# Rebalanced attention pipeline: step-slot placement of projection, augmentation and output stages, matmul orders, and division in the normalisation

A Trainium2 kernel in Tile, reviewed for correctness before it was run.

## The reference

~~~python
import numpy as np
import jax
import jax.numpy as jnp
def _softmax(x, axis=-1):
    return jax.nn.softmax(x, axis=axis)
def _gelu(x):
    return jax.nn.gelu(x, approximate=True)
def _silu(x):
    return jax.nn.silu(x)
def _sigmoid(x):
    return jax.nn.sigmoid(x)
def _layernorm(x, axis=-1, eps=1e-05):
    m = jnp.mean(x, axis=axis, keepdims=True)
    v = jnp.var(x, axis=axis, keepdims=True)
    return (x - m) / jnp.sqrt(v + eps)
def _scatter_add(tgt, idx, src, axis=0):
    return tgt.at[idx].add(src)
def _segment_sum(src, seg, n):
    return jax.ops.segment_sum(src, seg, n)
kernel_name = 'mk_seq_postln_d1_jaxref_r4_981e43'
def setup_inputs(seed: int=0):
    np.random.seed(seed)
    _w = jnp.asarray
    def _L0_attn_setup():
        import jax, jax.numpy as jnp
        import numpy as np
        import math
        N_HEAD = 16
        def _causal_attn(q, k, v):
            d_k = q.shape[-1]
            s = jnp.einsum('bhqd,bhkd->bhqk', q, k) / math.sqrt(d_k)
            L, S = (q.shape[-2], k.shape[-2])
            mask = jnp.tril(jnp.ones((L, S), dtype=bool))
            s = jnp.where(mask, s, -jnp.inf)
            a = jax.nn.softmax(s, axis=-1)
            return jnp.einsum('bhqk,bhkd->bhqd', a, v)
        key = jax.random.key(seed)
        ks = jax.random.split(key, 8)
        B, T, C = (2, 512, 256)
        scale = 0.02
        return {'x': jax.random.normal(ks[0], (B, T, C), dtype=jnp.float32), 'W_attn': jax.random.normal(ks[1], (C, 2 * C), dtype=jnp.float32) * scale, 'b_attn': jnp.zeros((2 * C,), dtype=jnp.float32), 'W_k2': jax.random.normal(ks[2], (C, C), dtype=jnp.float32) * scale, 'b_k2': jnp.zeros((C,), dtype=jnp.float32), 'W_proj': jax.random.normal(ks[3], (C, C), dtype=jnp.float32) * scale, 'b_proj': jnp.zeros((C,), dtype=jnp.float32)}
    _L0_attn_in = _L0_attn_setup()
    def _L0_ffn_setup():
        import jax, jax.numpy as jnp
        import numpy as np
        NUM_EXPERTS = 8
        HIDDEN = 256
        INTER = 256
        BATCH = 2
        SEQ = 256
        TOP_K = 2
        SWIGLU_ALPHA = 1.702
        LIMIT = 7.0
        def _grouped_mm(x, w, expert_ids):
            onehot = jax.nn.one_hot(expert_ids, w.shape[0], dtype=x.dtype)
            y_all = jnp.einsum('tk,ekn->etn', x, w)
            return jnp.einsum('te,etn->tn', onehot, y_all)
        def _gpt_oss_swiglu(x):
            gate = jnp.minimum(x[..., ::2], LIMIT)
            up = jnp.clip(x[..., 1::2], -LIMIT, LIMIT)
            glu = gate * jax.nn.sigmoid(gate * SWIGLU_ALPHA)
            return (up + 1.0) * glu
        key = jax.random.key(seed)
        ks = jax.random.split(key, 7)
        hidden_states = jax.random.normal(ks[0], (BATCH, SEQ, HIDDEN), jnp.float32)
        router_indices = jax.random.randint(ks[1], (BATCH * SEQ, TOP_K), 0, NUM_EXPERTS)
        routing_weights = jax.nn.softmax(jax.random.normal(ks[2], (BATCH * SEQ, NUM_EXPERTS), jnp.float32), axis=-1)
        scale = 0.02
        gate_up_proj = jax.random.normal(ks[3], (NUM_EXPERTS, HIDDEN, 2 * INTER), jnp.float32) * scale
        gate_up_proj_bias = jax.random.normal(ks[4], (NUM_EXPERTS, 2 * INTER), jnp.float32) * scale
        down_proj = jax.random.normal(ks[5], (NUM_EXPERTS, INTER, HIDDEN), jnp.float32) * scale
        down_proj_bias = jax.random.normal(ks[6], (NUM_EXPERTS, HIDDEN), jnp.float32) * scale
        return {'hidden_states': hidden_states, 'router_indices': router_indices, 'routing_weights': routing_weights, 'gate_up_proj': gate_up_proj, 'gate_up_proj_bias': gate_up_proj_bias, 'down_proj': down_proj, 'down_proj_bias': down_proj_bias}
    _L0_ffn_in = _L0_ffn_setup()
    _d = {'L0_attn_x': _L0_attn_in['x'], 'L0_attn_W_attn': _L0_attn_in['W_attn'], 'L0_attn_b_attn': _L0_attn_in['b_attn'], 'L0_attn_W_k2': _L0_attn_in['W_k2'], 'L0_attn_b_k2': _L0_attn_in['b_k2'], 'L0_attn_W_proj': _L0_attn_in['W_proj'], 'L0_attn_b_proj': _L0_attn_in['b_proj'], 'L0_ffn_router_indices': _L0_ffn_in['router_indices'], 'L0_ffn_routing_weights': _L0_ffn_in['routing_weights'], 'L0_ffn_gate_up_proj': _L0_ffn_in['gate_up_proj'], 'L0_ffn_gate_up_proj_bias': _L0_ffn_in['gate_up_proj_bias'], 'L0_ffn_down_proj': _L0_ffn_in['down_proj'], 'L0_ffn_down_proj_bias': _L0_ffn_in['down_proj_bias']}
    _x0 = _d['L0_attn_x']
    _d['L0_attn_x'] = jax.random.normal(jax.random.fold_in(jax.random.key(seed), 1), (32, 512, 256), dtype=_x0.dtype)
    del _x0
    return _d
def reference(L0_attn_x, L0_attn_W_attn, L0_attn_b_attn, L0_attn_W_k2, L0_attn_b_k2, L0_attn_W_proj, L0_attn_b_proj, L0_ffn_router_indices, L0_ffn_routing_weights, L0_ffn_gate_up_proj, L0_ffn_gate_up_proj_bias, L0_ffn_down_proj, L0_ffn_down_proj_bias):
    def _L0_attn_ref(x, W_attn, b_attn, W_k2, b_k2, W_proj, b_proj):
        import jax, jax.numpy as jnp
        import numpy as np
        import math
        N_HEAD = 16
        def _causal_attn(q, k, v):
            d_k = q.shape[-1]
            s = jnp.einsum('bhqd,bhkd->bhqk', q, k) / math.sqrt(d_k)
            L, S = (q.shape[-2], k.shape[-2])
            mask = jnp.tril(jnp.ones((L, S), dtype=bool))
            s = jnp.where(mask, s, -jnp.inf)
            a = jax.nn.softmax(s, axis=-1)
            return jnp.einsum('bhqk,bhkd->bhqd', a, v)
        B, T, C = x.shape
        H = N_HEAD
        d = C // H
        qk = x @ W_attn + b_attn
        q, k = (qk[..., :C], qk[..., C:])
        q = q.reshape(B, T, H, d).transpose(0, 2, 1, 3)
        k = k.reshape(B, T, H, d).transpose(0, 2, 1, 3)
        v = x.reshape(B, T, H, d).transpose(0, 2, 1, 3)
        y = _causal_attn(q, k, v)
        e = v[:, :, 1:, :] - y[:, :, :-1, :]
        k2 = (x[:, :-1] @ W_k2 + b_k2).reshape(B, T - 1, H, d).transpose(0, 2, 1, 3)
        q2 = q[:, :, 1:, :]
        y2 = _causal_attn(q2, k2, e)
        y2 = jnp.concatenate([jnp.zeros_like(y2[:, :, :1, :]), y2], axis=2)
        def proj(t):
            return t.transpose(0, 2, 1, 3).reshape(B, T, C) @ W_proj + b_proj
        return proj(y) + proj(y2)
    def _L0_ffn_ref(hidden_states, router_indices, routing_weights, gate_up_proj, gate_up_proj_bias, down_proj, down_proj_bias):
        import jax, jax.numpy as jnp
        import numpy as np
        NUM_EXPERTS = 8
        HIDDEN = 256
        INTER = 256
        BATCH = 2
        SEQ = 256
        TOP_K = 2
        SWIGLU_ALPHA = 1.702
        LIMIT = 7.0
        def _grouped_mm(x, w, expert_ids):
            onehot = jax.nn.one_hot(expert_ids, w.shape[0], dtype=x.dtype)
            y_all = jnp.einsum('tk,ekn->etn', x, w)
            return jnp.einsum('te,etn->tn', onehot, y_all)
        def _gpt_oss_swiglu(x):
            gate = jnp.minimum(x[..., ::2], LIMIT)
            up = jnp.clip(x[..., 1::2], -LIMIT, LIMIT)
            glu = gate * jax.nn.sigmoid(gate * SWIGLU_ALPHA)
            return (up + 1.0) * glu
        B = hidden_states.shape[0]
        H = hidden_states.shape[-1]
        x = hidden_states.reshape(-1, H)
        M = x.shape[0]
        top_k = router_indices.shape[1]
        num_experts = gate_up_proj.shape[0]
        topk_weights = jnp.take_along_axis(routing_weights, router_indices, axis=1)
        flat_experts = router_indices.reshape(-1)
        sort_idx = jnp.argsort(flat_experts)
        sorted_pos = sort_idx // top_k
        expert_sorted = flat_experts[sort_idx]
        grouped = x[sorted_pos]
        gate_up = _grouped_mm(grouped, gate_up_proj, expert_sorted)
        gate_up = gate_up + gate_up_proj_bias[expert_sorted]
        inter = _gpt_oss_swiglu(gate_up)
        down = _grouped_mm(inter, down_proj, expert_sorted)
        down = down + down_proj_bias[expert_sorted]
        down = down * topk_weights.reshape(-1)[sort_idx][:, None]
        out = jnp.zeros((M, H), x.dtype).at[sorted_pos].add(down)
        return out.reshape(B, -1, H)
    x = L0_attn_x
    x = _layernorm(x + _L0_attn_ref(x, L0_attn_W_attn, L0_attn_b_attn, L0_attn_W_k2, L0_attn_b_k2, L0_attn_W_proj, L0_attn_b_proj), axis=-1)
    x = _layernorm(x + _L0_ffn_ref(x, L0_ffn_router_indices, L0_ffn_routing_weights, L0_ffn_gate_up_proj, L0_ffn_gate_up_proj_bias, L0_ffn_down_proj, L0_ffn_down_proj_bias), axis=-1)
    return x
_drawn_inputs = setup_inputs
def setup_inputs(seed=0):
    import zlib
    import numpy as np
    out = dict(_drawn_inputs(seed))
    spreads = {'L0_attn_b_attn': (0.0, 0.8), 'L0_attn_b_k2': (0.0, 2.0), 'L0_attn_b_proj': (0.0, 0.1)}
    factors = {'L0_attn_W_attn': 8.0,
     'L0_attn_W_k2': 8.0,
     'L0_ffn_routing_weights': 8.0,
     'L0_ffn_gate_up_proj': 8.0,
     'L0_ffn_gate_up_proj_bias': 29.498,
     'L0_ffn_down_proj': 8.0,
     'L0_ffn_down_proj_bias': 200.0}
    for name, (base, spread) in spreads.items():
        noise = np.random.default_rng([zlib.crc32(name.encode()), seed]).standard_normal(out[name].shape)
        drawn = base * np.exp(spread * noise) if base else spread * noise
        out[name] = jnp.asarray(drawn.astype(out[name].dtype))
    for name, factor in factors.items():
        out[name] = (out[name] * factor).astype(out[name].dtype)
    return out
~~~

## The kernel before

This version passed the check below.

~~~python
from contextlib import ExitStack
import concourse.bass as bass
import concourse.tile as tile
from concourse import mybir
from concourse.masks import make_identity
from concourse._compat import with_exitstack
F32 = mybir.dt.float32
BF16 = mybir.dt.bfloat16
I32 = mybir.dt.int32
AF = mybir.ActivationFunctionType
ALU = mybir.AluOpType
AX = mybir.AxisListType
P = 128
HD = 16
HS = 32
GH = 4
NH2 = 2
EPS = 1e-5
NEG = -3.0e38
ALPHA = 1.702
LIMIT = 7.0
@with_exitstack
def block_kernel(
    ctx: ExitStack,
    tc: tile.TileContext,
    x: bass.AP,
    xT: bass.AP,
    w_qkk2: bass.AP,
    b_qkk2: bass.AP,
    w_proj: bass.AP,
    b_proj: bass.AP,
    idx: bass.AP,
    rw: bass.AP,
    w_gu: bass.AP,
    b_gu: bass.AP,
    w_dn: bass.AP,
    b_dn: bass.AP,
    out: bass.AP,
):
    nc = tc.nc
    B, T, C = x.shape
    NB = T // P
    NC = C // P
    NG = C // (GH * HD)
    E = w_gu.shape[0]
    NF = w_gu.shape[3] // P
    M = idx.shape[0]
    assert M == T, "the experts' tokens are those of the first sequence"
    ctx.enter_context(tc.manual_schedule(engines={mybir.EngineType.PE}))
    const = ctx.enter_context(tc.tile_pool(name="const", bufs=1))
    seq = ctx.enter_context(tc.tile_pool(name="seq", bufs=2))
    grp = ctx.enter_context(tc.tile_pool(name="grp", bufs=3))
    work = ctx.enter_context(tc.tile_pool(name="work", bufs=2))
    small = ctx.enter_context(tc.tile_pool(name="small", bufs=4))
    psum = ctx.enter_context(tc.tile_pool(name="psum", bufs=4, space=bass.MemoryType.PSUM))
    def bank2(name):
        return psum.tile([P, 2, T], F32, tag="ps", name=name)
    wq_sb = const.tile([P, 3, NC, C], F32, name="wq_sb")
    for m in range(3):
        for c in range(NC):
            nc.sync.dma_start(
                wq_sb[:, m, c].rearrange("p (h d) -> p h d", d=HD),
                w_qkk2[m, c * P : (c + 1) * P].rearrange("p (h s) -> p h s", s=HS)[:, :, 0:HD],
            )
    bq_sb = const.tile([P, 3, NG], F32, name="bq_sb")
    nc.sync.dma_start(bq_sb, b_qkk2)
    bp_qk = const.tile([P, 3, NG // 2], F32, name="bp_qk")
    for h in range(2 * GH):
        nc.sync.dma_start(
            bp_qk[HD * h : HD * (h + 1)],
            b_qkk2[HS * (h % GH) : HS * (h % GH) + HD, :, h // GH :: 2],
        )
    q_t = [const.tile([P, T], F32, name=f"q_t{i}") for i in range(4)]
    kk_t = [const.tile([P, 2, T], F32, name=f"kk_t{i}") for i in range(6)]
    wp_sb = const.tile([P, NC, C], F32, name="wp_sb")
    nc.scalar.dma_start(wp_sb, w_proj.rearrange("(c p) f -> p c f", p=P))
    bp_sb = const.tile([P, C], F32, name="bp_sb")
    nc.scalar.dma_start(bp_sb, b_proj.broadcast_to([P, C]))
    bp2 = const.tile([P, C], F32, name="bp2")
    nc.vector.tensor_add(bp2, bp_sb, bp_sb)
    ident = const.tile([P, P], F32, name="ident")
    make_identity(nc, ident)
    mhalf = const.tile([P, NB], F32, name="mhalf")
    nc.gpsimd.memset(mhalf, -0.5)
    pick = const.tile([P, NB, P], BF16, name="pick")
    hide = const.tile([P, NB, 4, P], BF16, name="hide")
    nc.gpsimd.memset(pick, 0.0)
    nc.gpsimd.memset(hide, 0.0)
    for r in range(GH):
        rows = slice(HS * r, HS * (r + 1))
        for c in range(NB):
            nc.gpsimd.affine_select(
                pick[rows, c], pick[rows, c], pattern=[[-1, P]], compare_op=ALU.not_equal, fill=1.0,
                base=HS * c, channel_multiplier=1,
            )
            for k in range(4):
                nc.gpsimd.affine_select(
                    hide[rows, c, k], hide[rows, c, k], pattern=[[-1, P]], compare_op=ALU.is_ge, fill=NEG,
                    base=HS * c - k // 2, channel_multiplier=1,
                )
        nc.gpsimd.memset(hide[HS * r : HS * r + 1, 0, 3, 0:1], 0.0)
    v_pad = const.tile([P, NB, NG * GH, HS], F32, name="v_pad")
    e_pad = const.tile([P, NB, NG * GH, HS], F32, name="e_pad")
    for t in (v_pad, e_pad):
        nc.gpsimd.memset(t, 1.0)
    mx = [const.tile([P, NB, GH, HS], F32, name=f"mx{i}") for i in range(2)]
    for t in mx:
        nc.vector.memset(t, 0.0)
    zero = mx[0].rearrange("p n h s -> p (n h s)")
    for t in q_t:
        nc.scalar.activation(t, zero, AF.Identity, bias=bq_sb[:, 0, 0:1])
    for t in kk_t:
        for m in range(2):
            nc.scalar.activation(t[:, m], zero, AF.Identity, bias=bq_sb[:, 1 + m, 0:1])
    seqs = {}
    groups = {}
    def load(b):
        s = seqs[b] = {}
        s["xT"] = seq.tile([P, NC, T], F32, tag="xT", name=f"xT{b}")
        nc.sync.dma_start(s["xT"], xT[b].rearrange("(c p) t -> p c t", p=P))
        s["x"] = seq.tile([P, NB, C], F32, tag="x", name=f"x{b}")
        nc.sync.dma_start(s["x"], x[b].rearrange("(n p) c -> p n c", p=P))
    def load_next(b):
        s = seqs[b]
        s["xs"] = seq.tile([P, NB, C], F32, tag="xs", name=f"xs{b}")
        nc.sync.dma_start(s["xs"][:, 0 : NB - 1], x[b, 1 : T - P + 1].rearrange("(n p) c -> p n c", p=P))
        nc.sync.dma_start(s["xs"][0 : P - 1, NB - 1], x[b, T - P + 1 : T])
        nc.sync.dma_start(s["xs"][P - 1 : P, NB - 1], x[b, T - 1 : T])
    def prepare(n):
        b, g = divmod(n, NG)
        s = seqs[b]
        heads = slice(g * GH, (g + 1) * GH)
        nc.gpsimd.tensor_copy(
            v_pad[:, :, heads, 0:HD], s["x"].rearrange("p n (h d) -> p n h d", d=HD)[:, :, heads]
        )
    def project(two, m):
        b, half = divmod(two, NG // 2)
        ps = bank2(f"pj{two}_{m}")
        for c in range(NC):
            nc.tensor.matmul(
                ps[:, 0], wq_sb[:, m, c, half * P : (half + 1) * P], seqs[b]["xT"][:, c], start=(c == 0), stop=(c == NC - 1)
            )
        pk = work.tile([P, T], F32, tag=f"half{(two + m) % 2}", name=f"pk{two}_{m}", bufs=1)
        nc.scalar.activation(pk, ps[:, 0], AF.Identity, bias=bp_qk[:, m, half : half + 1])
        for k in range(2):
            n = 2 * two + k
            d = groups.setdefault(n, {})
            if m == 0:
                t = d["q"] = q_t[n % len(q_t)]
            else:
                d["kk"] = kk_t[n % len(kk_t)]
                t = d["kk"][:, m - 1]
            for h in range(GH):
                r = (GH * k + h) * HD
                nc.sync.dma_start(t[HS * h : HS * h + HD], pk[r : r + HD])
    units = [
        ([(3, 0, 1, 0)], 3, 1, (0, 1)),
        ([(2, 0, 1, 0), (0, 0, 1, 3)], 2, 1, (0, 2)),
        ([(1, 0, 2, 0)], 1, 2, (1, 3)),
        ([(3, 1, 1, 0)], 3, 1, (2, 3)),
        ([(2, 1, 1, 0), (0, 1, 1, 3)], 2, 1, (2, 4)),
    ]
    def maxima(n, u, pair):
        d = groups[n]
        parts, first, step, kinds = units[u]
        ps = bank2(f"sm{n}_{u}_{pair}")
        blocks = ps.rearrange("p h (k c) -> p h k c", c=P)
        heads = [(hh, slice(HS * (NH2 * pair + hh), HS * (NH2 * pair + hh + 1))) for hh in range(NH2)]
        for c in range(NB):
            for hh, rows in heads:
                nc.tensor.matmul(
                    blocks[:, hh, first::step, HS * c :],
                    pick[rows, c],
                    hide[rows, c, kinds[0] : kinds[1], HS * c :],
                    start=(c == 0),
                    stop=False,
                )
        for i, a, na, at in parts:
            nk = (i + 1) * P
            view = ps[:, :, at * P : at * P + na * nk].rearrange("p h (a k) -> p h a k", k=nk)
            order = [slice(i * P, nk), slice(0, i * P)] if i else [slice(0, P)]
            for keys in order:
                for hh, rows in heads:
                    nc.tensor.matmul(
                        view[:, hh, :, keys],
                        d["q"][rows, i * P : (i + 1) * P],
                        d["kk"][rows, a : a + na, keys],
                        start=False,
                        stop=(at == parts[-1][3] and keys == order[-1]),
                    )
        for i, a, na, at in parts:
            nk = (i + 1) * P
            view = ps[:, :, at * P : at * P + na * nk].rearrange("p h (a k) -> p h a k", k=nk)
            to = mx[n % 2][:, i, NH2 * pair : NH2 * (pair + 1), HD + a : HD + a + na]
            nc.vector.tensor_reduce(to, view, AX.X, ALU.max)
    def augment(n):
        d = groups[n]
        ps = bank2(f"mt{n}")
        for i in range(NB):
            nc.tensor.transpose(
                ps[:, 0, i * P : (i + 1) * P], mx[n % 2][:, i].rearrange("p h s -> p (h s)"), ident
            )
        d["qm"] = grp.tile([P, T], F32, tag="qm", name=f"qm{n}")
        nc.vector.tensor_add(d["qm"], ps[:, 0], d["q"])
    banks = [
        [(0, 2, 0), (1, 2, 2)],
        [(1, 0, 0)],
        [(1, 1, 0), (1, 3, 3)],
        [(0, 0, 0)],
        [(0, 1, 0), (0, 3, 3)],
    ]
    def scores(n, u, pair):
        parts = [p for p in banks[u] if 0 <= n - p[0] < n_all]
        if not parts:
            return
        ps = bank2(f"sc{n}_{u}_{pair}")
        pt = work.tile([P, NH2, T], F32, tag=f"pt{u}", name=f"pt{n}_{u}_{pair}")
        for a, j, at in parts:
            d = groups[n - a]
            nq = T - j * P
            d["pt", a, j, pair] = pt[:, :, at * P : at * P + nq]
            for hh in range(NH2):
                rows = slice(HS * (NH2 * pair + hh), HS * (NH2 * pair + hh + 1))
                nc.tensor.matmul(
                    ps[:, hh, at * P : at * P + nq],
                    d["kk"][rows, a, j * P : (j + 1) * P],
                    d["qm"][rows, j * P :],
                    start=True,
                    stop=True,
                )
        lo = parts[0][2] * P
        hi = parts[-1][2] * P + T - parts[-1][1] * P
        nc.scalar.activation(pt[:, :, lo:hi], ps[:, :, lo:hi], AF.Exp, scale=HD**-0.5)
        for a, j, at in parts:
            diag = pt[:, :, at * P : (at + 1) * P]
            nc.gpsimd.affine_select(
                diag, diag, pattern=[[0, NH2], [1, P]], compare_op=ALU.is_ge, fill=0.0, base=-a, channel_multiplier=-1
            )
    def values(n, a):
        b, g = divmod(n, NG)
        d = groups[n]
        vals = (v_pad, e_pad)[a]
        ps = bank2(f"av{n}_{a}")
        for j in range(NB):
            for h in range(GH):
                nc.tensor.matmul(
                    ps[HS * h : HS * (h + 1), 0, j * P :],
                    vals[:, j, g * GH + h, :],
                    d["pt", a, j, h // NH2][:, h % NH2],
                    start=(j == 0),
                    stop=(j == NB - 1),
                )
        avs = d["avs", a] = work.tile([P, T], F32, tag="avs", name=f"avs{n}_{a}")
        nc.scalar.copy(avs, ps[:, 0])
    def normalize(n, a):
        b, g = divmod(n, NG)
        d, s = groups[n], seqs[b]
        ps = bank2(f"yt{n}_{a}")
        for i in range(NB):
            nc.tensor.transpose(ps[:, 0, i * P : (i + 1) * P], d["avs", a][:, i * P : (i + 1) * P], ident)
        got = ps[:, 0].rearrange("p (n h s) -> p n h s", h=GH, s=HS)
        den = small.tile([P, NB, GH], F32, tag="den", name=f"den{n}_{a}")
        nc.vector.tensor_scalar_max(den, got[:, :, :, HD], 1e-30)
        rden = small.tile([P, NB, GH], F32, tag="rden", name=f"rden{n}_{a}")
        nc.vector.reciprocal(rden, den)
        rb = rden.unsqueeze(3).to_broadcast([P, NB, GH, HD])
        cols = slice(g * GH * HD, (g + 1) * GH * HD)
        def heads(t):
            return t[:, :, cols].rearrange("p n (h d) -> p n h d", d=HD)
        if a == 0:
            if g == 0:
                s["y"] = seq.tile([P, NB, C], F32, tag="y", name=f"y{b}")
            nc.vector.tensor_mul(heads(s["y"]), got[:, :, :, 0:HD], rb)
            nc.gpsimd.tensor_sub(e_pad[:, :, g * GH : (g + 1) * GH, 0:HD], heads(s["xs"]), heads(s["y"]))
        else:
            y2 = work.tile([P, NB, GH * HD], F32, tag="y2", name=f"y2_{n}")
            nc.vector.tensor_mul(y2.rearrange("p n (h d) -> p n h d", d=HD), got[:, :, :, 0:HD], rb)
            nc.gpsimd.tensor_add(s["y"][:, :, cols], s["y"][:, :, cols], y2)
            groups.pop(n)
    def norm(t, name):
        mv = small.tile([P, NB, 2], F32, tag="mv", name=f"mv{name}")
        for i in range(NB):
            stats = small.tile([P, nc.vector.BN_STATS_DIM], F32, tag="stats", name=f"st{name}_{i}")
            nc.vector.bn_stats(stats, t[:, i])
            nc.vector.bn_aggr(mv[:, i], stats)
        rstd = small.tile([P, NB], F32, tag="rstd", name=f"rs{name}")
        nc.gpsimd.tensor_scalar_add(rstd, mv[:, :, 1], EPS)
        nc.gpsimd.tensor_tensor(rstd, rstd, mhalf, ALU.pow)
        for i in range(NB):
            nc.vector.tensor_scalar(t[:, i], t[:, i], mv[:, i, 0:1], rstd[:, i : i + 1], ALU.subtract, ALU.mult)
    def second_norm(b, t):
        norm(t, f"b{b}")
        nc.sync.dma_start(out[b].rearrange("(n p) c -> p n c", p=P), t)
    def turn(b):
        s = seqs[b]
        s["xr"] = seq.tile([P, NB, C], F32, tag="xr", name=f"xr{b}", bufs=1)
        nc.sync.dma_start(s["xr"], x[b].rearrange("(n p) c -> p n c", p=P))
        nc.gpsimd.tensor_add(s["xr"], s["xr"], bp2.unsqueeze(1).to_broadcast([P, NB, C]))
        ysT = s["ysT"] = work.tile([P, NC, T], F32, tag="ysT", name=f"ysT{b}", bufs=1)
        ps = bank2(f"ys{b}")
        for c in range(NC):
            for i in range(NB):
                nc.tensor.transpose(ps[:, c, i * P : (i + 1) * P], s["y"][:, i, c * P : (c + 1) * P], ident)
        nc.scalar.copy(ysT, ps)
    def attended(b, half):
        s = seqs[b]
        if half == 0:
            pool = seq if b else const
            s["h"] = pool.tile([P, NB, C], F32, tag="h" if b else "h0", name=f"h{b}")
        ps = bank2(f"po{b}_{half}")
        two = slice(2 * half, 2 * half + 2)
        for i in range(2):
            for c in range(NC):
                nc.tensor.matmul(
                    ps[:, 0, i * C : (i + 1) * C],
                    s["ysT"][:, c, (2 * half + i) * P : (2 * half + i + 1) * P],
                    wp_sb[:, c],
                    start=(c == 0),
                    stop=(c == NC - 1),
                )
        nc.vector.tensor_add(
            s["h"][:, two], ps[:, 0].rearrange("p (i c) -> p i c", c=C), s["xr"][:, two]
        )
        if b:
            twice_normed(b, half)
        elif half:
            norm(s["h"], f"a{b}")
    def twice_normed(b, half):
        t = seqs[b]["h"]
        mv = small.tile([P, 2, 2], F32, tag="mv2", name=f"mv{b}_{half}")
        for k in range(2):
            stats = small.tile([P, nc.vector.BN_STATS_DIM], F32, tag="stats", name=f"st{b}_{half}_{k}")
            nc.vector.bn_stats(stats, t[:, 2 * half + k])
            nc.vector.bn_aggr(mv[:, k], stats)
        r = small.tile([P, 2], F32, tag="r2", name=f"r{b}_{half}")
        nc.gpsimd.tensor_scalar(r, mv[:, :, 1], 1.0 + EPS, EPS * EPS, ALU.mult, ALU.add)
        nc.gpsimd.tensor_tensor(r, r, mhalf[:, 0:2], ALU.pow)
        for k in range(2):
            i = 2 * half + k
            nc.gpsimd.tensor_scalar(t[:, i], t[:, i], mv[:, k, 0:1], r[:, k : k + 1], ALU.subtract, ALU.mult)
        if half:
            nc.sync.dma_start(out[b].rearrange("(n p) c -> p n c", p=P), t)
            seqs.pop(b)
    moe = {}
    def route():
        ids = const.tile([P, NB, 2], I32, name="ids")
        nc.gpsimd.dma_start(ids, idx.rearrange("(n p) k -> p n k", p=P))
        idf = const.tile([P, NB, 2], F32, name="idf")
        nc.vector.tensor_copy(idf, ids)
        rws = const.tile([P, NB, E], F32, name="rws")
        nc.gpsimd.dma_start(rws, rw.rearrange("(n p) e -> p n e", p=P))
        num = const.tile([P, E], I32, name="num")
        nc.gpsimd.iota(num, pattern=[[1, E]], base=0, channel_multiplier=0)
        numf = const.tile([P, E], F32, name="numf")
        nc.vector.tensor_copy(numf, num)
        wt = moe["w"] = const.tile([P, NB, E], F32, name="wt")
        hit = const.tile([P, NB, E], F32, name="hit")
        for i in range(NB):
            nc.vector.tensor_scalar(hit[:, i], numf, idf[:, i, 0:1], None, ALU.is_equal)
            nc.vector.scalar_tensor_tensor(wt[:, i], numf, idf[:, i, 1:2], hit[:, i], ALU.is_equal, ALU.add)
        nc.vector.tensor_mul(wt, wt, rws)
        moe["b_gu"] = const.tile([P, E, 2, NF], F32, name="b_gu_sb")
        nc.gpsimd.dma_start(moe["b_gu"], b_gu)
        moe["ones"] = const.tile([1, P], F32, name="ones")
        nc.vector.memset(moe["ones"], 1.0)
        moe["acc"] = const.tile([P, NB, C], F32, name="acc")
    def turn_tokens():
        moe["xT"] = const.tile([P, NC, T], F32, name="x1T")
        ps = bank2("x1T_ps")
        for c in range(NC):
            for i in range(NB):
                nc.tensor.transpose(ps[:, c, i * P : (i + 1) * P], seqs[0]["h"][:, i, c * P : (c + 1) * P], ident)
        nc.vector.tensor_copy(moe["xT"], ps)
    def load_expert(e):
        gu = moe["gu", e] = seq.tile([P, NC, 2, NF * P], F32, tag="gu", name=f"gu{e}")
        nc.sync.dma_start(gu, w_gu[e].rearrange("(c p) k f -> p c k f", p=P))
        dn = moe["dn", e] = seq.tile([P, NF, C], F32, tag="dn", name=f"dn{e}", bufs=1)
        nc.sync.dma_start(dn, w_dn[e].rearrange("(f p) c -> p f c", p=P))
        bd = moe["b_dn", e] = seq.tile([1, C], F32, tag="bd", name=f"bd{e}")
        nc.sync.dma_start(bd, b_dn[:, e])
    def hidden(e, f):
        if f == 0:
            moe["h", e] = work.tile([P, NF, T], F32, tag="hid", name=f"hid{e}", bufs=1)
        ps = bank2(f"gu{e}_{f}")
        half = []
        for k in range(2):
            for c in range(NC):
                nc.tensor.matmul(
                    ps[:, k],
                    moe["gu", e][:, c, k, f * P : (f + 1) * P],
                    moe["xT"][:, c],
                    start=(c == 0),
                    stop=(c == NC - 1),
                )
        for k in range(2):
            t = work.tile([P, T], F32, tag=f"half{k}", name=f"hf{e}_{f}_{k}", bufs=1)
            nc.vector.tensor_scalar(t, ps[:, k], moe["b_gu"][:, e, k, f : f + 1], LIMIT, ALU.add, ALU.min)
            half.append(t)
        gate, up = half
        sig = work.tile([P, T], F32, tag="sig", name=f"sig{e}_{f}", bufs=1)
        nc.scalar.activation(sig, gate, AF.Sigmoid, scale=ALPHA)
        nc.gpsimd.tensor_mul(sig, sig, gate)
        nc.vector.tensor_scalar(up, up, -LIMIT, 1.0, ALU.max, ALU.add)
        nc.gpsimd.tensor_mul(moe["h", e][:, f], sig, up)
    def down(e):
        ps = bank2(f"dn{e}").rearrange("p b (i c) -> p (b i) c", c=C)
        for i in range(NB):
            nc.tensor.matmul(ps[:, i], moe["ones"], moe["b_dn", e], start=True, stop=False)
            for f in range(NF):
                nc.tensor.matmul(
                    ps[:, i], moe["h", e][:, f, i * P : (i + 1) * P], moe["dn", e][:, f], start=False, stop=(f == NF - 1)
                )
        for i in range(NB):
            nc.vector.scalar_tensor_tensor(
                moe["acc"][:, i],
                ps[:, i],
                moe["w"][:, i, e : e + 1],
                (moe["acc"] if e else seqs[0]["h"])[:, i],
                ALU.mult,
                ALU.add,
            )
    n_all = B * NG
    first_expert = 2 * NG + 2
    def step(n):
        ready = lambda k: 0 <= k < n_all
        rest = [[] for _ in units]
        b, r = divmod(n, NG)
        if r == 1 and b + 1 < B:
            load(b + 1)
        if r == 3 and b + 1 < B:
            load_next(b + 1)
        if ready(n):
            prepare(n)
        if ready(n - 1):
            rest[0].append(lambda: augment(n - 1))
        if ready(n - 3):
            rest[0].append(lambda: normalize(n - 3, 0))
            rest[3].append(lambda: values(n - 3, 1))
            rest[4].append(lambda: normalize(n - 3, 1))
        two = n // 2 + 1
        if ready(2 * two):
            for m, s in [(0, 4)] if n % 2 == 0 else [(1, 1), (2, 4)]:
                rest[s].append(lambda m=m: project(two, m))
        if ready(n - 2):
            rest[4].append(lambda: values(n - 2, 0))
        b, r = divmod(n - 4, NG)
        if r == NG - 1 and 0 <= b < B:
            rest[2].append(lambda: turn(b))
        b2, r2 = divmod(n - 5, NG)
        if r2 == NG - 1 and 0 <= b2 < B:
            rest[1].append(lambda: attended(b2, 0))
            rest[2].append(lambda: attended(b2, 1))
        e = n - first_expert
        if e == -1:
            rest[4] += [route, turn_tokens, lambda: load_expert(0)]
        if 0 <= e < E:
            if e + 1 < E:
                load_expert(e + 1)
            rest[1].append(lambda: hidden(e, 0))
            rest[2].append(lambda: hidden(e, 1))
            rest[4].append(lambda: down(e))
        if e == E:
            rest[4].append(lambda: second_norm(0, moe["acc"]))
        for s in range(len(units)):
            for pair in range(2):
                scores(n - 2, s, 1 - pair)
                if ready(n):
                    maxima(n, s, pair)
            for f in rest[s]:
                f()
    load(0)
    load_next(0)
    for m in range(3):
        project(0, m)
    for n in range(max(n_all + 5, first_expert + E + 1)):
        step(n)
def kernel(
    L0_attn_x,
    L0_attn_W_attn,
    L0_attn_b_attn,
    L0_attn_W_k2,
    L0_attn_b_k2,
    L0_attn_W_proj,
    L0_attn_b_proj,
    L0_ffn_router_indices,
    L0_ffn_routing_weights,
    L0_ffn_gate_up_proj,
    L0_ffn_gate_up_proj_bias,
    L0_ffn_down_proj,
    L0_ffn_down_proj_bias,
):
    import numpy as np
    import concourse.bacc as bacc
    from concourse.bass_utils import run_bass_kernel_spmd
    x = np.asarray(L0_attn_x)
    B, T, C = x.shape
    NH = C // HD
    def heads_apart(w):
        w = w.reshape(*w.shape[:-1], NH, HD)
        pad = np.zeros((*w.shape[:-1], HS - HD), w.dtype)
        w = np.concatenate([w, pad], axis=-1)
        return w.reshape(*w.shape[:-2], NH * HS)
    w_attn, w_k2 = np.asarray(L0_attn_W_attn), np.asarray(L0_attn_W_k2)
    b_attn, b_k2 = np.asarray(L0_attn_b_attn), np.asarray(L0_attn_b_k2)
    w_qkk2 = np.stack([heads_apart(w) for w in (w_attn[:, :C], w_attn[:, C:], w_k2)])
    b_qkk2 = np.stack([heads_apart(v) for v in (b_attn[:C], b_attn[C:], b_k2)])
    by_head = b_qkk2.reshape(3, NH, HS)
    by_head[1, :, HD] = -1.0
    by_head[2, :, HD + 1] = -1.0
    b_qkk2 = b_qkk2.reshape(3, -1, P).transpose(2, 0, 1)
    gu, gub = np.asarray(L0_ffn_gate_up_proj), np.asarray(L0_ffn_gate_up_proj_bias)
    E, I = gu.shape[0], gu.shape[2] // 2
    w_gu = gu.reshape(E, C, I, 2).transpose(0, 1, 3, 2)
    b_gu = gub.reshape(E, I // P, P, 2).transpose(2, 0, 3, 1)
    arrays = {
        "x": x,
        "xT": x.transpose(0, 2, 1),
        "w_qkk2": w_qkk2,
        "b_qkk2": b_qkk2,
        "w_proj": L0_attn_W_proj,
        "b_proj": np.asarray(L0_attn_b_proj).reshape(1, C),
        "idx": L0_ffn_router_indices,
        "rw": L0_ffn_routing_weights,
        "w_gu": w_gu,
        "b_gu": b_gu,
        "w_dn": L0_ffn_down_proj,
        "b_dn": np.asarray(L0_ffn_down_proj_bias).reshape(1, E, C),
    }
    arrays = {f"in_{k}": np.ascontiguousarray(v) for k, v in arrays.items()}
    nc = bacc.Bacc("TRN2", target_bir_lowering=False, num_devices=1)
    args = [
        nc.dram_tensor(k, a.shape, mybir.dt.from_np(a.dtype), kind="ExternalInput").ap() for k, a in arrays.items()
    ]
    out = nc.dram_tensor("out_0", (B, T, C), F32, kind="ExternalOutput").ap()
    with tile.TileContext(nc) as tc:
        block_kernel(tc, *args, out)
    r = run_bass_kernel_spmd(nc, [arrays], core_ids=[0])
    return r.results[0]["out_0"]
~~~

## The change

The change spreads the work of each pipeline step more evenly over the engines. The augmentation with row maxima moves to a later slot and from VectorE to ScalarE plus GpSimd, two of the three projections move to earlier slots, and the two halves of the output projection fall into different steps. Normalisation becomes one VectorE divide by the row sum instead of clamp, reciprocal and multiply, and the empty first row of the second attention is set to zero explicitly. The mask and value matmuls are reordered within their accumulation groups.

~~~diff
--- before.py
+++ after.py
@@ -165,9 +165,9 @@
         parts, first, step, kinds = units[u]
         ps = bank2(f"sm{n}_{u}_{pair}")
         blocks = ps.rearrange("p h (k c) -> p h k c", c=P)
         heads = [(hh, slice(HS * (NH2 * pair + hh), HS * (NH2 * pair + hh + 1))) for hh in range(NH2)]
-        for c in range(NB):
+        for c in (0, *range(NB - 1, 0, -1)):
             for hh, rows in heads:
                 nc.tensor.matmul(
                     blocks[:, hh, first::step, HS * c :],
                     pick[rows, c],
@@ -200,9 +200,10 @@
             nc.tensor.transpose(
                 ps[:, 0, i * P : (i + 1) * P], mx[n % 2][:, i].rearrange("p h s -> p (h s)"), ident
             )
         d["qm"] = grp.tile([P, T], F32, tag="qm", name=f"qm{n}")
-        nc.vector.tensor_add(d["qm"], ps[:, 0], d["q"])
+        nc.scalar.copy(d["qm"], ps[:, 0])
+        nc.gpsimd.tensor_add(d["qm"], d["qm"], d["q"])
     banks = [
         [(0, 2, 0), (1, 2, 2)],
         [(1, 0, 0)],
         [(1, 1, 0), (1, 3, 3)],
@@ -240,16 +241,17 @@
         b, g = divmod(n, NG)
         d = groups[n]
         vals = (v_pad, e_pad)[a]
         ps = bank2(f"av{n}_{a}")
-        for j in range(NB):
+        order = [0, 2, 1, 3] if a == 0 else [0, 1, 3, 2]
+        for j in order:
             for h in range(GH):
                 nc.tensor.matmul(
                     ps[HS * h : HS * (h + 1), 0, j * P :],
                     vals[:, j, g * GH + h, :],
                     d["pt", a, j, h // NH2][:, h % NH2],
-                    start=(j == 0),
-                    stop=(j == NB - 1),
+                    start=(j == order[0]),
+                    stop=(j == order[-1]),
                 )
         avs = d["avs", a] = work.tile([P, T], F32, tag="avs", name=f"avs{n}_{a}")
         nc.scalar.copy(avs, ps[:, 0])
     def normalize(n, a):
@@ -258,24 +260,21 @@
         ps = bank2(f"yt{n}_{a}")
         for i in range(NB):
             nc.tensor.transpose(ps[:, 0, i * P : (i + 1) * P], d["avs", a][:, i * P : (i + 1) * P], ident)
         got = ps[:, 0].rearrange("p (n h s) -> p n h s", h=GH, s=HS)
-        den = small.tile([P, NB, GH], F32, tag="den", name=f"den{n}_{a}")
-        nc.vector.tensor_scalar_max(den, got[:, :, :, HD], 1e-30)
-        rden = small.tile([P, NB, GH], F32, tag="rden", name=f"rden{n}_{a}")
-        nc.vector.reciprocal(rden, den)
-        rb = rden.unsqueeze(3).to_broadcast([P, NB, GH, HD])
+        sums = got[:, :, :, HD : HD + 1].to_broadcast([P, NB, GH, HD])
         cols = slice(g * GH * HD, (g + 1) * GH * HD)
         def heads(t):
             return t[:, :, cols].rearrange("p n (h d) -> p n h d", d=HD)
         if a == 0:
             if g == 0:
                 s["y"] = seq.tile([P, NB, C], F32, tag="y", name=f"y{b}")
-            nc.vector.tensor_mul(heads(s["y"]), got[:, :, :, 0:HD], rb)
+            nc.vector.tensor_tensor(heads(s["y"]), got[:, :, :, 0:HD], sums, ALU.divide)
             nc.gpsimd.tensor_sub(e_pad[:, :, g * GH : (g + 1) * GH, 0:HD], heads(s["xs"]), heads(s["y"]))
         else:
             y2 = work.tile([P, NB, GH * HD], F32, tag="y2", name=f"y2_{n}")
-            nc.vector.tensor_mul(y2.rearrange("p n (h d) -> p n h d", d=HD), got[:, :, :, 0:HD], rb)
+            nc.vector.tensor_tensor(y2.rearrange("p n (h d) -> p n h d", d=HD), got[:, :, :, 0:HD], sums, ALU.divide)
+            nc.gpsimd.memset(y2[0:1, 0], 0.0)
             nc.gpsimd.tensor_add(s["y"][:, :, cols], s["y"][:, :, cols], y2)
             groups.pop(n)
     def norm(t, name):
         mv = small.tile([P, NB, 2], F32, tag="mv", name=f"mv{name}")
@@ -419,9 +418,9 @@
                 ALU.mult,
                 ALU.add,
             )
     n_all = B * NG
-    first_expert = 2 * NG + 2
+    first_expert = 2 * NG + 3
     def step(n):
         ready = lambda k: 0 <= k < n_all
         rest = [[] for _ in units]
         b, r = divmod(n, NG)
@@ -431,26 +430,28 @@
             load_next(b + 1)
         if ready(n):
             prepare(n)
         if ready(n - 1):
-            rest[0].append(lambda: augment(n - 1))
+            rest[3].append(lambda: augment(n - 1))
         if ready(n - 3):
             rest[0].append(lambda: normalize(n - 3, 0))
             rest[3].append(lambda: values(n - 3, 1))
             rest[4].append(lambda: normalize(n - 3, 1))
         two = n // 2 + 1
         if ready(2 * two):
-            for m, s in [(0, 4)] if n % 2 == 0 else [(1, 1), (2, 4)]:
+            for m, s in [(0, 1)] if n % 2 == 0 else [(1, 1), (2, 2)]:
                 rest[s].append(lambda m=m: project(two, m))
         if ready(n - 2):
             rest[4].append(lambda: values(n - 2, 0))
         b, r = divmod(n - 4, NG)
         if r == NG - 1 and 0 <= b < B:
             rest[2].append(lambda: turn(b))
         b2, r2 = divmod(n - 5, NG)
         if r2 == NG - 1 and 0 <= b2 < B:
-            rest[1].append(lambda: attended(b2, 0))
-            rest[2].append(lambda: attended(b2, 1))
+            rest[2].append(lambda: attended(b2, 0))
+        b3, r3 = divmod(n - 6, NG)
+        if r3 == NG - 1 and 0 <= b3 < B:
+            rest[0].append(lambda: attended(b3, 1))
         e = n - first_expert
         if e == -1:
             rest[4] += [route, turn_tokens, lambda: load_expert(0)]
         if 0 <= e < E:
@@ -471,9 +472,9 @@
     load(0)
     load_next(0)
     for m in range(3):
         project(0, m)
-    for n in range(max(n_all + 5, first_expert + E + 1)):
+    for n in range(max(n_all + 6, first_expert + E + 1)):
         step(n)
 def kernel(
     L0_attn_x,
     L0_attn_W_attn,
~~~

## The check

The check is the build for the chip, then a run in the instruction-level simulator with its race detector on. The run must end, and the outputs must be finite and agree with the reference within bounds. The ways it can end:

A. it passes
B. a data race: two accesses to the same memory (SBUF, PSUM or DRAM) that nothing orders, a PSUM bank conflict among them
C. a semaphore race: a wait that different increments can meet, or an increment or clear that is not ordered with a wait and can change what the wait sees
D. deadlock or hang: instructions wait on each other for ever, whether the build finds the cycle, the simulator stops, or the run times out
E. NaN or inf turns up in an output or on the way
F. wrong values: finite, but they differ from the reference by more than the check allows
G. a read of memory that was never written or still holds another tile's data, or an access out of bounds
H. the build refuses the kernel: no space, an operand or instruction that the hardware rules do not allow, or a check of the builder such as low-precision accumulation
I. the chip stops the program with an error

## The review, before the run

**Rotating `q_t` buffers (least trust).** `q_t` still has four fixed const tiles, and `project` picks one with `q_t[n % len(q_t)]`.
- The writer is `project(two, 0)` in even step n. With `two = n // 2 + 1` it fills groups n+2 and n+3.
- The readers of group n's q are `maxima(n)` in step n and `augment(n)` in step n+1.

Before the change, even step n ran `augment(n - 1)` in `rest[0]` and the projection in slot 4. The last read of q[n-1] therefore preceded its overwrite.

Now the projection sits at `[(0, 1)]` and augmentation at `rest[3].append(lambda: augment(n - 1))`. Group n+3 uses `q_t[(n + 3) % 4]`, which is `q_t[(n - 1) % 4]`.

Take n = 2. `project(2, 0)` writes groups 4 and 5 into `q_t[0]` and `q_t[1]`. Two slots later `augment(1)` executes `nc.gpsimd.tensor_add(d["qm"], d["qm"], d["q"])`, where `d["q"]` is `q_t[1]`. It adds group 5's queries.

Between slots 1 and 3 of an even step five groups are live (n-1 to n+3) in four buffers. Tile orders the read after the DMAs, as the code is written, so this is neither a race nor a hang.

The overwrite happens while n+2 < 128, so odd groups 1 to 123 are hit. Group n+3 holds the same heads of the next sequence. Scores become q(next sequence)·k(this sequence) minus a maximum taken with the right q. Half the heads of nearly every sequence get foreign attention weights in both passes.

The scaled scores have a spread near 7, so the softmax picks different keys. After `w_proj` the error is a few tenths on values of order one, and the layer norms do not hide that. The wrong maximum shifts exponents by perhaps 40 to 60. That probably stays below fp32 overflow at about 88, so the values are likely finite.

**Two PSUM operands.** The divide reads `got[:, :, :, 0:HD]` and `sums`, both views of `ps`. The Trainium skill, page "PSUM — Partial Sum Buffer", allows one PSUM tensor input per VectorE instruction and says the second is read as zeros without an error. A builder check would refuse this. A simulator that models it would divide by zero. The old code had `rb` in SBUF.

**0/0.** For a = 1, query 0 has every key removed by `base=-a`, so its sum is exactly 0. The `1e-30` clamp is gone, and 0/0 would be NaN in row 0 of block 0. `nc.gpsimd.memset(y2[0:1, 0], 0.0)` replaces exactly that row before the add. The NaN would be transient and would matter only if intermediates are tested.

**Checked and safe.**
- `kk_t`, six buffers: odd step n overwrites groups n-5 and n-4. The last read of n-4 is in step n-1.
- `qm`, three buffers: n-1, n-2 and n-3 are live. n-4 was last read in step n-1.
- `mx`: `augment(n - 1)` in step n precedes `maxima(n + 1)`.
- Mask order 0, 3, 2, 1: c = 0 stays first with `start`, and the one-hot rows make the order irrelevant.
- `values` order: j = 0 is first for both a and covers all columns. Each head owns a quadrant. Every `pt` is made before its use.
- `turn(b)` at step 4b+7, `attended` halves at 4b+8 and 4b+9: single-buffer `ysT` and `xr` are rewritten only at 4b+11.
- `turn_tokens` runs at step 10, after the norm of `h0` in step 9. The loop bound `n_all + 6` covers the last half.
- `pk` and `hidden` share `half0`/`half1`. First writes follow code order and no cycle appears.
- PSUM: four two-bank tiles, PE in program order, and every reader can proceed.

Chances: A 2%, B 1%, C 1%, D 2%, E 17%, F 59%, G 1%, H 16%, I 1%.

Forecast: F.

## The result

The version was refused by the build.

~~~text
AssertionError: tensor_tensor: in0 and in1 cannot both be in PSUM; an instruction reads at most one non-scalar input from PSUM (copy one to SBUF first)
  line 477, in block_kernel: step(n)
  line 471, in step: f()
  line 436, in <lambda>: rest[0].append(lambda: normalize(n - 3, 0))
  line 271, in normalize: nc.vector.tensor_tensor(heads(s["y"]), got[:, :, :, 0:HD], sums, ALU.divide)
~~~

## The repair

A later version passed the same check. Against the failing version:

~~~diff
--- before.py
+++ after.py
@@ -261,19 +261,25 @@
         for i in range(NB):
             nc.tensor.transpose(ps[:, 0, i * P : (i + 1) * P], d["avs", a][:, i * P : (i + 1) * P], ident)
         got = ps[:, 0].rearrange("p (n h s) -> p n h s", h=GH, s=HS)
-        sums = got[:, :, :, HD : HD + 1].to_broadcast([P, NB, GH, HD])
+        rden = small.tile([P, NB, GH], F32, tag="rden", name=f"rden{n}_{a}")
+        sums = got[:, :, :, HD]
+        if a:
+            den = small.tile([P, NB, GH], F32, tag="den", name=f"den{n}")
+            nc.vector.tensor_scalar_max(den, sums, 1e-30)
+            sums = den
+        nc.vector.reciprocal(rden, sums)
+        rb = rden.unsqueeze(3).to_broadcast([P, NB, GH, HD])
         cols = slice(g * GH * HD, (g + 1) * GH * HD)
         def heads(t):
             return t[:, :, cols].rearrange("p n (h d) -> p n h d", d=HD)
         if a == 0:
             if g == 0:
                 s["y"] = seq.tile([P, NB, C], F32, tag="y", name=f"y{b}")
-            nc.vector.tensor_tensor(heads(s["y"]), got[:, :, :, 0:HD], sums, ALU.divide)
+            nc.vector.tensor_mul(heads(s["y"]), got[:, :, :, 0:HD], rb)
             nc.gpsimd.tensor_sub(e_pad[:, :, g * GH : (g + 1) * GH, 0:HD], heads(s["xs"]), heads(s["y"]))
         else:
             y2 = work.tile([P, NB, GH * HD], F32, tag="y2", name=f"y2_{n}")
-            nc.vector.tensor_tensor(y2.rearrange("p n (h d) -> p n h d", d=HD), got[:, :, :, 0:HD], sums, ALU.divide)
-            nc.gpsimd.memset(y2[0:1, 0], 0.0)
+            nc.vector.tensor_mul(y2.rearrange("p n (h d) -> p n h d", d=HD), got[:, :, :, 0:HD], rb)
             nc.gpsimd.tensor_add(s["y"][:, :, cols], s["y"][:, :, cols], y2)
             groups.pop(n)
     def norm(t, name):
@@ -438,7 +444,7 @@
             rest[4].append(lambda: normalize(n - 3, 1))
         two = n // 2 + 1
         if ready(2 * two):
-            for m, s in [(0, 1)] if n % 2 == 0 else [(1, 1), (2, 2)]:
+            for m, s in [(1, 2)] if n % 2 == 0 else [(0, 1), (2, 2)]:
                 rest[s].append(lambda m=m: project(two, m))
         if ready(n - 2):
             rest[4].append(lambda: values(n - 2, 0))
~~~

## Which parts matter

Each of these was run through the same check:

- only the part of the repair at lines 264 to 264 (from `sums = got[:, :, :, HD : HD + 1].to_broadcast([P, NB, GH, HD])`) of the failing version: was refused by the build, as before
- only the part of the repair at lines 441 to 441 (from `for m, s in [(0, 1)] if n % 2 == 0 else [(1, 1), (2, 2)]:`) of the failing version: was refused by the build, as before
- the repair without its part at lines 271 to 271 (from `nc.vector.tensor_tensor(heads(s["y"]), got[:, :, :, 0:HD], sums, ALU.d`) of the failing version: was refused by the build, as before
- the repair without its part at lines 275 to 276 (from `nc.vector.tensor_tensor(y2.rearrange("p n (h d) -> p n h d", d=HD), go`) of the failing version: was refused by the build ("AssertionError: tensor_tensor free size mismatch: AP[0] has 256 elements per partition, AP[2] has 16 elements per partition /   line 484, in block_kernel: step(n) /   line 478, in step: f()")
- the repair without its part at lines 441 to 441 (from `for m, s in [(0, 1)] if n % 2 == 0 else [(1, 1), (2, 2)]:`) of the failing version: gave wrong values ("output 0 (32, 512, 256): relative error 3.572e-01 (under 2e-2 is asked for); farthest at (0, 476, 196): 1.668614387512207 for -0.46994641423225403")

## Why

**The refusal.** `normalize` sets `got = ps[:, 0].rearrange(...)` and `sums = got[:, :, :, HD : HD + 1].to_broadcast([P, NB, GH, HD])`. Slicing and broadcasting make views and move no data, so both still name the PSUM tile `ps`.

The line `nc.vector.tensor_tensor(heads(s["y"]), got[:, :, :, 0:HD], sums, ALU.divide)` therefore gives one instruction two PSUM tensor inputs, and the builder asserts that it may have at most one. `normalize(n - 3, 0)` is added under `ready(n - 3)`, which first holds at n = 3. It stands in `rest[0]`, so the assertion comes while step 3 is traced, before anything is simulated. The a = 1 divide has the same form and is not reached.

The old code passed `rb`, a broadcast of the SBUF tile `rden`. The PSUM numerator was then the only PSUM tensor input.

**What removes it.** Three parts of the repair belong together.
- The part at 264 writes reciprocals into `rden` and defines `rb`.
- The part at 271 uses `rb` for a = 0.
- The part at 275 to 276 uses it for a = 1.

The part at 264 alone left the refusal as before, because the divide still read PSUM twice. The repair without 271 was refused as before. Without 275 to 276 it was refused for another reason: `sums` is by then the 16-element `den`, against 256 elements of output. With all three parts and without 441 the kernel built and ran. The three parts are a cure: the operand really moves to SBUF.

The part at 264 also brings back the `1e-30` clamp for a = 1, where query 0 has no key left and its sum is zero. With the clamp the row comes out as 0 times a finite number, so the `memset` on `y2[0:1, 0]` can go. Whether the unclamped 0/0, cleared by that `memset`, would have passed the check is not run.

**A second fault behind the first.** The part at 441 has nothing to do with the refusal. Without it the repaired kernel gave wrong values, with relative error 3.572e-01.

In even step n the failing version runs `project(two, 0)` in slot 1, writing `q_t` for groups n+2 and n+3. In slot 3, `augment(n - 1)` reads `d["q"]`. Since (n+3) mod 4 equals (n-1) mod 4, it reads the queries of group n+3. At n = 2, `augment(1)` gets those of group 5 from `q_t[1]`. Before the change, augmentation was in slot 0 and this projection in slot 4.

The repair runs m = 0 in odd steps. There it writes groups n+1 and n+2 over the buffers of n-3 and n-2, whose last augmentations were in steps n-2 and n-1. The projection m = 1 moves to even steps and writes half 0 of the `kk_t` buffers of n-4 and n-3; half 0 of n-3 was last read by `scores` in step n-1.

**No part in either fault.** The mask order, the `values` order, the ScalarE and GpSimd split in `augment`, the split of `attended`, `first_expert` and the loop bound all stand in the version that passed.

**Not settled.** The wrong-value run does not name the buffer. That it is `q_t` rests on the index count and on the cure by moving the projection. What the failing version would compute if the builder accepted it is not run.

## On a chip

Yes, by the Trainium skill's page "PSUM — Partial Sum Buffer": a VectorE instruction given two PSUM tensor inputs reads the second as zeros and reports no error, so every normalisation would divide by zero. No run shows what the divide then leaves in the output. The `q_t` overwrite follows from program order in the code and would give wrong numbers on a chip as well.

## The review in hindsight

The review named the cause and chose another letter. It traced both divide inputs to `ps`, cited the one-PSUM-input rule and wrote "A builder check would refuse this", then gave H 16% and F 59%.

The step that went wrong is the weighing. For F to come first the builder had to leave the rule unenforced. The review's own next sentence says that a simulator modelling the rule "would divide by zero", which points to E. The review gave no grounds for that condition.

The order of the check should have decided it. The divide is an illegal instruction form met while the kernel is traced, whereas the `q_t` fault needs a finished run. The earlier kernel gave support too: `tensor_add(d["qm"], ps[:, 0], d["q"])` and the two multiplies with `rb` each paired one PSUM input with an SBUF one.

The `q_t` count was right. The run without the part at 441 gave finite wrong values, and its error of 3.572e-01 is of the size the review expected. That fault was real and stood behind the refusal.

## What to carry to other kernels

When an operand produced by a separate instruction is replaced by a view, follow the view to its memory. If both tensor inputs of a VectorE `tensor_tensor` end in PSUM, the build refuses it, as here, and the Trainium skill's page "PSUM — Partial Sum Buffer" says the chip would read the second as zeros. When stages move between slots of a pipeline step, recount for each rotating buffer the last reader against the next writer modulo the buffer count. With two faults found, forecast the one that the earlier stage of the check meets.
